# A change to a kernel

A Trainium2 kernel in raw Bass. Each change is traced through the code before it is run; then its result is given, and at the end why.

## The inputs

From the reference program:

~~~python
kernel_name = 'mk_hybrid_d1_jaxref_r8_1a0be8'
~~~

The reference program's inputs, by name, type and shape:

~~~text
L0_attn_a_x: float32 [8, 512, 128]
L0_attn_a_w_qkv: float32 [384, 128]
L0_attn_a_w_gated: float32 [128, 128]
L0_attn_a_w_proj: float32 [128, 128]
L0_attn_a_gn_weight: float32 [128]
L0_attn_a_gn_bias: float32 [128]
L0_attn_b_log_dt: float32 [128, 1]
L0_attn_b_log_A_real: float32 [128, 16]
L0_attn_b_A_imag: float32 [128, 16]
L0_attn_b_B: float32 [128, 16, 2]
L0_attn_b_C: float32 [128, 16, 2]
L0_attn_b_D: float32 [128]
L0_ffn_router_w: float32 [128, 4]
L0_ffn_router_b: float32 [4]
L0_ffn_w1: float32 [4, 128, 512]
L0_ffn_w3: float32 [4, 128, 512]
L0_ffn_w2: float32 [4, 512, 128]
~~~

## The kernel

This version passes the check below. Parts that the changes do not touch are left out, as marked.

~~~python
from contextlib import ExitStack
import numpy as np
import concourse.bass as bass
from concourse import mybir
F32 = mybir.dt.float32
F32R = mybir.dt.float32r
ALU = mybir.AluOpType
ACT = mybir.ActivationFunctionType
AX_X = mybir.AxisListType.X
P = 128
B, T, C = 8, 512, 128
NC = T // P
H, HD = 16, 8
HG = 4
E, F = 4, 512
FC = F // P
NCH = E * FC
NS = 16
EPS = 1e-5
PER_TURN = (28, 54, 38)
BEHIND = 3
LATE, PARTS = 16 * 5, 16 * 6
# ... lines 23 to 48 left out
    def __init__(self, eng, sem):
        self.eng, self.sem, self.base, self.k, self.loops = eng, sem, 0, 0, 0
    def did(self, ins):
        ins.then_inc(self.sem, 1)
        self.k += 1
    def link(self, ins):
        self.did(ins)
        self.wait()
    def wait(self, back=0):
        self.eng.wait_ge(self.sem, self.base + self.k - back)
def steps(eng, own, first, step, last):
    first()
    if own is None:
        with eng.Fori(0, (B - 2) // 2) as j:
            step(2 * j + 1, 1)
            step(2 * j + 2, 0)
    else:
        k0, per = own.k, PER_TURN[own.loops]
        with eng.Fori(0, (B - 2) // 2) as j:
            own.base, own.k = k0 + j * per, 0
            step(2 * j + 1, 1)
            step(2 * j + 2, 0)
            assert own.k == per, own.k
        own.base, own.k = 0, k0 + (B - 2) // 2 * per
        own.loops += 1
    last()
def build(nc, x, w5, wv, wp, gn, log_dt, log_a, a_im, bc, cc, dd, rw, rb, w1, w3, w2,
          rope, causal, same_head, head_mean, onehot, ident, lower, out):
    ctx = ExitStack()
    with ctx:
        def sem(name):
            return ctx.enter_context(nc.semaphore(name))
        def alloc(stack, name, shape, dt=F32):
            return stack.enter_context(nc.sbuf_tensor(name, shape, dt))
        bank = [ctx.enter_context(nc.psum_tensor(f"bank{i}", [P, 512], F32)) for i in range(8)]
        gate_rows = nc.dram_tensor("gate_rows", (2, 2, P * NC * E), F32, kind="Internal").ap()
        X = alloc(ctx, "X", [P, B, NC, C])
        W1 = [alloc(ctx, f"W1{s}", [P, E, F], F32R) for s in ("hi", "lo")]
        W3 = [alloc(ctx, f"W3{s}", [P, E, F], F32R) for s in ("hi", "lo")]
        ID = alloc(ctx, "ID", [P, P])
# ... lines 89 to 95 left out
        RW = alloc(ctx, "RW", [P, P])
        RB = alloc(ctx, "RB", [P, 1, E])
        LG = alloc(ctx, "LG", [P, NC, E])
        LD = alloc(ctx, "LD", [P, NC, E])
        LE = alloc(ctx, "LE", [P, NC, E])
        mx = alloc(ctx, "mx", [P, NC])
        GT = alloc(ctx, "GT", [P, NC, E, E])
        EQ = alloc(ctx, "EQ", [P, NC, E, E])
        LOWER = alloc(ctx, "LOWER", [P, NC, E, E])
# ... lines 105 to 107 left out
        G = alloc(ctx, "G", [P, NC, E])
        EULER = alloc(ctx, "EULER", [P, NS])
        xs = [[alloc(ctx, f"x{s}0", [P, T], F32R) for s in ("hi", "lo")]]
        GB = [alloc(ctx, "GB0", [P, T, E])]
        att = ExitStack()
        with att:
            QE = [alloc(att, f"QE{i}", [P, H, T]) for i in range(2)]
# ... lines 115 to 117 left out
            RP = alloc(att, "RP", [P, 4, T])
            CAUS = alloc(att, "CAUS", [P, HG, P])
            SAME = alloc(att, "SAME", [P, P])
            HMEAN = alloc(att, "HMEAN", [P, P])
            ONEHOT = alloc(att, "ONEHOT", [P, H])
            GN = alloc(att, "GN", [P, 2])
# ... lines 124 to 126 left out
            V = [alloc(att, f"V{i}", [P, NC, C]) for i in range(2)]
            VE = [alloc(att, f"VE{i}", [P, NC, HG, C]) for i in range(2)]
            PR = alloc(att, "PR", [P, 8, HG, P])
            t1 = alloc(att, "t1", [P, T])
            t2 = alloc(att, "t2", [P, T])
            SG = [alloc(att, f"SG{i}", [P, T]) for i in range(2)]
# ... lines 133 to 145 left out
        DD = alloc(ctx, "DD", [P, 1])
        DT = alloc(ctx, "DT", [P, 1])
        L2 = alloc(ctx, "L2", [P, B, 2, NS])
        tmp = alloc(ctx, "tmp", [P, B, 2, NS])
        K = alloc(ctx, "K", [P, B])
# ... lines 151 to 157 left out
        XT = alloc(ctx, "XT", [P, B, T])
        DK = alloc(ctx, "DK", [P, B, P])
# ... lines 160 to 166 left out
        half_set, zero_set, ve_zero, euler_set = (
            sem("half_set"), sem("zero_set"), sem("ve_zero"), sem("euler_set"))
        w_hi, w_lo = ([sem(f"w_{s}{i}") for i in range(3)] for s in ("hi", "lo"))
        dve_own, pool_own = sem("dve_own"), sem("pool_own")
        a_ve, a_rs, a_xn = sem("a_variance"), sem("a_rstd"), sem("a_normed")
        KINDS = {"T": 1, "q": 1, "k": 1, "v": 1, "kt": 1, "gn": 0, "proj": 0, "qs": 0, "ks": 0, "g": 0}
# ... lines 173 to 177 left out
        sc_ready, sc_copied, p_dve, p_pool, pv_done = (
            sem("sc_ready"), sem("sc_copied"), sem("p_dve"), sem("p_pool"), sem("pv_done"))
        st_ready, st_sb, y_sb = sem("st_ready"), sem("st_sb"), sem("y_sb")
        gm_ready, gv_ready, gr_ready, og_ready, x1_done = (
            sem("gm_ready"), sem("gv_ready"), sem("gr_ready"), sem("og_ready"), sem("x1_done"))
# ... lines 183 to 189 left out
        def read_of(kind, m):
            return {"T": (xnT_ready, m + 1), "v": (v_ready, 5 * m + 5), "kt": (ktok_ready, m + 1),
                    "q": (rope_done, 4 * m + 1), "qs": (rope_done, 4 * m + 2),
                    "k": (rope_done, 4 * m + 3), "ks": (rope_done, 4 * m + 4),
                    "g": (sg_ready, m + 1), "gn": (gn_read, m + 1), "proj": (x1_done, m + 1)}[kind]
# ... lines 195 to 209 left out
        def ready_for(eng, kind, m):
            eng.wait_ge(made[kind], m + 1)
            return bank[6 + KINDS[kind]]
        def wait_apart(eng, semaphore, value):
            if not isinstance(value, int):
                value = eng.to_reg(value)
                eng.wait_ge(x_first, 16)
            eng.wait_ge(semaphore, value)
        def batch(m):
            return X[:, m:m + 1] if isinstance(m, int) else X[:, bass.ds(m, 1)]
        def tiles(m):
            return [batch(m)[:, 0, c, :] for c in range(NC)]
        def beside(k, *parts):
            for part in parts:
                if k in part:
                    part[k]()
        def begun(i, n):
            return not (isinstance(i, int) and i < n)
# ... lines 228 to 253 left out
            def gates_out(g, p):
                sp.wait_ge(mix["gates"], g + 1)
                row = gate_rows[0, p]
                sp.dma_start(row.rearrange("(c q e) -> q c e", c=NC, e=E), G[:])\
                    .then_inc(mix["gst"], 16)
                sp.wait_ge(mix["gst"], 16 * (g + 1))
                sp.dma_start(GB[p][:].rearrange("q t e -> q (t e)"),
                             row.partition_broadcast(P)).then_inc(mix["gld"], 16)
            def s4d_parts():
                sp.wait_ge(sc_ready, 16 * B)
                parts = ((DT[:], log_dt), (rows[:, 0], log_a), (rows[:, 1], a_im),
                         (BC4[:, 0:2], bc), (BC4[:, 2:4], cc),
                         (DD[:], dd.rearrange("(h o) -> h o", o=1)))
                for dst, src in parts:
                    sp.dma_start(dst, src).then_inc(par_in, 16)
                assert 16 * len(parts) == PARTS
# ... lines 270 to 281 left out
        def _(pe):
            def front_T(m, p):
                pe.wait_ge(a_xn, m + 1)
                ps = free_for(pe, "T", m)
                for c in range(NC):
                    mm = pe.transpose(ps[:, c * P:(c + 1) * P], xn[:, c, :], ID[:])
                mm.then_inc(made["T"], 1)
            def project(kind, i, m, p):
                ps = free_for(pe, kind, m)
                pe.wait_ge(xnT_ready, m + 1)
                pe.matmul(ps[:], Wq5[:, i, :], xnT[:], start=True, stop=True).then_inc(made[kind], 1)
            def project_v(m, p):
                ps = free_for(pe, "v", m)
                for c in range(NC):
                    mm = pe.matmul(ps[:, c * P:(c + 1) * P], xnT[:, c * P:(c + 1) * P], Wv[:],
                                   start=True, stop=True)
                mm.then_inc(made["v"], 1)
            def front_kt(m, p):
                ps = free_for(pe, "kt", m)
                pe.wait_ge(qk_ready, 2 * m + 2)
                for c in range(NC):
                    mm = pe.transpose(ps[:, c * P:(c + 1) * P], kT[p][:, c * P:(c + 1) * P], ID[:])
                mm.then_inc(made["kt"], 1)
# ... lines 305 to 321 left out
            def state(n, p, c):
                pe.wait_ge(ktok_ready, n + 1)
                if begun(3 * n + c, 1):
                    pe.wait_ge(st_sb, 3 * n + c)
                pe.matmul(bank[5][:, 0:C], ktok[p][:, c, :], V[p][:, c, :], start=(c == 0),
                          stop=(c == 2), skip_group_check=True).then_inc(st_ready, 1)
            def mix_v(n, p, c):
                cs = slice(c * P, (c + 1) * P)
                if c == 0 and begun(n, 1):
                    pe.wait_ge(y_sb, n)
                if c:
                    pe.wait_ge(st_sb, 3 * n + c)
                    pe.matmul(bank[4][:, cs], STsb[:, c, :], qT[p][:, cs], start=True, stop=False,
                              skip_group_check=True)
                pe.wait_ge(p_dve, 12 * n + 3 * c + 3)
                pe.wait_ge(p_pool, 4 * n + c + 1)
                for i in range(HG):
                    for hg in range(HG):
                        mm = pe.matmul(bank[4][32 * hg:32 * hg + 32, cs],
                                       VE[p][:, c, i, 32 * hg:32 * hg + 32],
                                       PR[:, (4 * c + hg) % 8, i, :],
                                       start=(c == 0 and i == 0), stop=(i == HG - 1),
                                       skip_group_check=True)
                mm.then_inc(pv_done, 1)
            def group_mean(m):
                pe.wait_ge(gm_ready, m + 1)
                ps = free_for(pe, "gn", m)
                pe.matmul(ps[:, 0:2], HMEAN[:], gmv[:], start=True, stop=True).then_inc(made["gn"], 1)
            def project_out(m):
                pe.wait_ge(og_ready, m + 1)
                ps = free_for(pe, "proj", m)
                for c in range(NC):
                    mm = pe.matmul(ps[:, c * P:(c + 1) * P], og[:, c * P:(c + 1) * P], Wp[:],
                                   start=True, stop=True)
                mm.then_inc(made["proj"], 1)
            def step(n, p, extra={}, front=True, tail=True):
                q = 1 - p
                for s in range(16):
                    scores(n, p, s)
                    if s in (4, 7, 10):
                        state(n, p, s // 3 - 1)
                    if s == 1 and tail:
                        mix_v(n - 1, q, 3)
                    if s == 4 and tail:
                        group_mean(n - 1)
                    if s == 5:
                        if front:
                            front_T(n + 1, q)
                        mix_v(n, p, 0)
                    if s == 8 and tail:
                        project_out(n - 1)
                    if s == 9:
                        mix_v(n, p, 1)
                    if s == 13:
                        mix_v(n, p, 2)
                    if front:
                        for at, kind, i in ((7, "q", 0), (9, "qs", 1), (10, "k", 2), (11, "ks", 3),
                                            (13, "g", 4)):
                            if s == at:
                                project(kind, i, n + 1, q)
                        if s == 12:
                            project_v(n + 1, q)
                        if s == 14:
                            front_kt(n + 1, q)
                    beside(s, extra)
            def tile_T(g):
                pe.wait_ge(mix["xn"], g + 1)
                if begun(g, 1):
                    pe.wait_ge(mix["lr"], g)
                for c in range(NC):
                    mm = pe.transpose(bank[7][:, c * P:(c + 1) * P], xn[:, c, :], ID[:])
                mm.then_inc(mix["T"], 1)
            def logits(g):
                pe.wait_ge(mix["xT"], g + 1)
                pe.wait_ge(mix["hx"], g + 1)
                for c in range(NC):
                    mm = pe.matmul(bank[7][:, c * P:(c + 1) * P], xnT[:, c * P:(c + 1) * P],
                                   RW[:], start=True, stop=True)
                mm.then_inc(mix["lg"], 1)
            def split_product(ps, w, cols, v, start, stop):
                for a, (i, j) in enumerate(((0, 0), (0, 1), (1, 0))):
                    mm = pe.matmul(ps[:], w[i][cols], v[j][:], start=(start and a == 0),
                                   stop=(stop and a == 2))
                return mm
            def up(g, p, k):
                e, m = divmod(k, FC)
                cols = (slice(None), e, slice(m * P, (m + 1) * P))
                i = NCH * g + k
                if begun(i, 2):
                    pe.wait_ge(mix["sa"], i - 1)
                split_product(bank[k % 2], W1, cols, xs[p], True, True).then_inc(mix["a"], 1)
                if begun(i, 2):
                    pe.wait_ge(mix["h"], i - 1)
                split_product(bank[2 + k % 2], W3, cols, xs[p], True, True).then_inc(mix["b"], 1)
            def down(g, k):
                e, m = divmod(k, FC)
                if m == 0 and begun(4 * g + e, 2):
                    pe.wait_ge(mix["og"], 4 * g + e - 1)
                pe.wait_ge(mix["lo"], NCH * g + k + 1)
                mm = split_product(bank[4 + e % 2], W2, (slice(None), k, slice(None)), hs[k % 4],
                                   m == 0, m == FC - 1)
                if m == FC - 1:
                    mm.then_inc(mix["o"], 1)
            def tile_back(g):
                pe.wait_ge(mix["os"], g + 1)
                for c in range(NC):
                    mm = pe.transpose(bank[6][:, c * P:(c + 1) * P],
                                      oacc[:, c * P:(c + 1) * P], ID[:])
                mm.then_inc(mix["ob"], 1)
            def turn(b):
                pe.wait_ge(s_xn, b + 1)
                pe.wait_ge(mix["lr"], b + 3)
                for c in range(NC):
                    mm = pe.transpose(bank[7][:, c * P:(c + 1) * P], xns[:, c, :], ID[:])
                mm.then_inc(s_T, 1)
            def convolve(b):
                pe.wait_ge(s_xT, b + 1)
                pe.wait_ge(dk_ready, b + 1)
                pe.wait_ge(mix["xd"], B - 2 if b < 2 else B - 1 if b < B - 2 else B)
                if b:
                    pe.wait_ge(x3_done, b)
                for c in range(NC):
                    cs = slice(c * P, (c + 1) * P)
                    for l in range(b + 1):
                        mm = pe.matmul(bank[6][:, cs], XT[:, b - l, cs], DK[:, l, :],
                                       start=(l == 0), stop=(l == b))
                mm.then_inc(s_y, 1)
            def front_at(g, later=0):
                return {7 + later: lambda: tile_T(g), 10 + later: lambda: logits(g)}
            def tail_at(g):
                return {0: lambda: down(g, NCH - 3), 1: lambda: down(g, NCH - 2),
                        2: lambda: down(g, NCH - 1), 5: lambda: tile_back(g)}
            def turn_at(b):
                return {14: lambda: turn(b)}
            def mixture_step(g, p, *others):
                pe.wait_ge(mix["lx"], g + 1)
                for k in range(NCH):
                    up(g, p, k)
                    if k >= BEHIND:
                        down(g, k - BEHIND)
                    beside(k, *others)
            def first_step(n, p):
                mixture_step(n, p, tail_at(n - 1), front_at(n + 1), turn_at(n - 1))
            def second_step(n, p):
                mixture_step(B + n, p, tail_at(B + n - 1), front_at(B + n + 1),
                             {4: lambda: pe.wait_ge(x3_done, B)})
            pe.wait_ge(att_in, 32)
            front_T(0, 0)
            for kind, i in (("q", 0), ("qs", 1), ("k", 2), ("ks", 3)):
                project(kind, i, 0, 0)
            pe.wait_ge(rope_in, 48)
            project_v(0, 0)
            project("g", 4, 0, 0)
            front_kt(0, 0)
            pe.wait_ge(ve_zero, 2)
            pe.wait_ge(v_ready, 5)
            pe.wait_ge(late_in, LATE)
            pe.wait_ge(zero_set, 5)
            steps(pe, None, lambda: step(0, 0, tail=False), step, lambda: step(
                B - 1, 1, {5: lambda: tile_T(0), 9: lambda: logits(0)}, front=False))
            pe.wait_ge(p_dve, 3 * NC * B)
            pe.wait_ge(w_lo[0], 1)
            pe.wait_ge(w_lo[1], 1)
            steps(pe, None, lambda: mixture_step(0, 0, front_at(1), {
                0: lambda: mix_v(B - 1, 1, 3), 2: lambda: (
                    group_mean(B - 1), pe.wait_ge(w_lo[2], 1), pe.wait_ge(y_sb, B)),
                6: lambda: project_out(B - 1)}), first_step,
                lambda: mixture_step(B - 1, 1, {
                    1: lambda: convolve(0), 3: lambda: convolve(1),
                    5: lambda: pe.wait_ge(x3_done, 2), 8: lambda: convolve(2),
                    10: lambda: convolve(3), 12: lambda: convolve(4), 14: lambda: convolve(5)},
                    tail_at(B - 2), front_at(B, 1), turn_at(B - 2)))
            steps(pe, None, lambda: mixture_step(B, 0, tail_at(B - 1), front_at(B + 1), {
                10: lambda: convolve(B - 2), 14: lambda: turn(B - 1),
                15: lambda: convolve(B - 1)}), second_step,
                lambda: mixture_step(2 * B - 1, 1, tail_at(2 * B - 2)))
            for k in (0, 1, 2, 5):
                tail_at(2 * B - 1)[k]()
        @block.scalar
        def _(act):
            def spread(m, p, k):
                hg, i = divmod(k, 3)
                h = 4 * hg + (0, 2, 3)[i]
                if k == 0:
                    act.wait_ge(qk_ready, 2 * m + 1)
                nc.scalar.activation(QE[p][:, h, :], qT[p][:], ACT.Copy,
                                     scale=ONEHOT[:, h:h + 1]).then_inc(qe_act, 1)
            def copy_T(m):
                ps = ready_for(act, "T", m)
                nc.scalar.activation(xnT[:], ps[:], ACT.Copy).then_inc(xnT_ready, 1)
            def copy_v(m, p):
                ps = ready_for(act, "v", m)
                nc.scalar.activation(V[p][:].rearrange("p c h -> p (c h)"), ps[:], ACT.Copy)\
                    .then_inc(v_ready, 1)
                pv = ps[:].rearrange("p (c g i d) -> p c g i d", c=NC, g=HG, i=HG)
                vv = VE[p][:].rearrange("p c i (g j d) -> p c i g j d", g=HG, j=HG)
                for i in range(HG):
                    nc.scalar.activation(vv[:, :, i, :, i, :], pv[:, :, :, i, :], ACT.Copy)\
                        .then_inc(v_ready, 1)
            def gate(m, p):
                ps = ready_for(act, "g", m)
                nc.scalar.activation(SG[p][:], ps[:], ACT.Silu).then_inc(sg_ready, 1)
            def copy_kt(m, p):
                ps = ready_for(act, "kt", m)
                nc.scalar.activation(ktok[p][:].rearrange("p c h -> p (c h)"), ps[:], ACT.Copy)\
                    .then_inc(ktok_ready, 1)
            def copy_scores(n, c):
                k = 4 * n + c
                if begun(k, 2):
                    act.wait_ge(pv_done, k - 1)
                act.wait_ge(sc_ready, 16 * n + 4 * c + 4)
                nc.scalar.activation(PR[:, (4 * c + 3) % 8].rearrange("p i t -> p (i t)"), bank[3][:],
                                     ACT.Copy).then_inc(sc_copied, 1)
            def read_y(m):
                act.wait_ge(pv_done, 4 * m + 4)
                nc.scalar.activation(Ysb[:], bank[4][:], ACT.Copy).then_inc(y_sb, 1)
            def step(n, p, extra={}, front=True, tail=True):
                q = 1 - p
                if tail:
                    read_y(n - 1)
                copy_scores(n, 0)
                if front:
                    copy_T(n + 1)
                beside(0, extra)
                copy_scores(n, 1)
                beside(1, extra)
                if front:
                    for k in range(3):
                        spread(n + 1, q, k)
                copy_scores(n, 2)
                beside(2, extra)
                if front:
                    for k in range(3, 6):
                        spread(n + 1, q, k)
                    copy_v(n + 1, q)
                    gate(n + 1, q)
                copy_scores(n, 3)
                if front:
                    for k in range(6, 12):
                        spread(n + 1, q, k)
                    copy_kt(n + 1, q)
            def first():
                copy_T(0)
                for k in range(12):
                    spread(0, 0, k)
                    if k == 2:
                        copy_v(0, 0)
                        gate(0, 0)
                        copy_kt(0, 0)
                step(0, 0, tail=False)
            def high(i, dst, raw):
                act.wait_ge(w_in[i], 16)
                nc.scalar.activation(dst[0][:], raw, ACT.Copy).then_inc(w_hi[i], 1)
            def mixture_front(g, p):
                act.wait_ge(mix["T"], g + 1)
                if begun(g, 1):
                    act.wait_ge(mix["lx"], g)
                    act.wait_ge(mix["lg"], g)
                nc.scalar.activation(xnT[:], bank[7][:], ACT.Copy).then_inc(mix["xT"], 1)
                if begun(g, 2):
                    act.wait_ge(mix["b"], NCH * (g - 1))
                nc.scalar.activation(xs[p][0][:], bank[7][:], ACT.Copy).then_inc(mix["hx"], 1)
            def hidden_high(g, k):
                act.wait_ge(mix["h"], NCH * g + k + 1)
                nc.scalar.activation(hs[k % 4][0][:], hf[k % 2][:], ACT.Copy)\
                    .then_inc(mix["hi"], 1)
            def turned(b):
                act.wait_ge(s_T, b + 1)
                dst = XT[:, b, :] if isinstance(b, int) else (
                    XT[:, bass.ds(b, 1), :].rearrange("p o t -> p (o t)"))
                nc.scalar.activation(dst, bank[7][:], ACT.Copy).then_inc(s_xT, 1)
            def diagonal(l):
                act.wait_ge(k_ready, 1)
                nc.scalar.activation(DK[:, l, :], ID[:], ACT.Copy, scale=K[:, l:l + 1])\
                    .then_inc(dk_ready, 1)
            def front_at(g, p, later=0):
                return {8 + later: lambda: mixture_front(g, p)}
            def tail_at(g):
                return {0: lambda: hidden_high(g, NCH - 1)}
            def turn_at(b):
                return {15: lambda: turned(b)}
            def mixture_step(g, p, *others):
                for k in range(NCH):
                    i = NCH * g + k
                    act.wait_ge(mix["a"], i + 1)
                    if begun(i, 2):
                        act.wait_ge(mix["h"], i - 1)
                    nc.scalar.activation(sa[k % 2][:], bank[k % 2][:], ACT.Silu)\
                        .then_inc(mix["sa"], 1)
                    if k:
                        hidden_high(g, k - 1)
                    beside(k, *others)
            def first_step(n, p):
                mixture_step(n, p, tail_at(n - 1), front_at(n + 1, 1 - p), turn_at(n - 1))
            def second_step(n, p):
                mixture_step(B + n, p, tail_at(B + n - 1), front_at(B + n + 1, 1 - p))
            act.wait_ge(rope_in, 48)
            act.wait_ge(ve_zero, 2)
            steps(act, None, first, step, lambda: step(B - 1, 1, {
                0: lambda: high(0, W1, W1raw), 1: lambda: (high(1, W3, W3raw), mixture_front(0, 0)),
                2: lambda: high(2, W2, W2raw)}, front=False))
            read_y(B - 1)
            steps(act, None, lambda: mixture_step(0, 0, front_at(1, 1)), first_step,
                  lambda: mixture_step(B - 1, 1, tail_at(B - 2), front_at(B, 0, 1), turn_at(B - 2),
                                       {k: lambda k=k: diagonal(k) for k in range(B)}))
            steps(act, None, lambda: mixture_step(B, 0, tail_at(B - 1), front_at(B + 1, 1), {
                15: lambda: turned(B - 1)}), second_step,
                lambda: mixture_step(2 * B - 1, 1, tail_at(2 * B - 2)))
            tail_at(2 * B - 1)[0]()
        @block.vector
        def _(dve):
            own = Own(dve, dve_own)
            tt, ts, stt = nc.vector.tensor_tensor, nc.vector.tensor_scalar, nc.vector.scalar_tensor_tensor
            def norm_stats(src, st, mv_, ve, ready):
                for c in range(NC):
                    own.did(nc.vector.bn_stats(st[:, c, :], src[c]))
                wait_apart(dve, dve_own, own.base + own.k)
                for c in range(NC):
                    own.did(nc.vector.bn_aggr(mv_[:, c, :], st[:, c, :]))
                own.wait()
                ts(ve, mv_[:, :, 1], EPS, None, ALU.add).then_inc(ready, 1)
            def norm_apply(dst, src, mv_, rs, done):
                for c in range(NC):
                    a = ts(dst[:, c, :], src[c], mv_[:, c, 0:1], rs[:, c:c + 1],
                           ALU.subtract, ALU.mult)
                a.then_inc(done, 1)
            def a_stats(m):
                if isinstance(m, int):
                    dve.wait_ge(*[(x_first, 16), (x_second, 16)][m])
                norm_stats(tiles(m), stats, mv, veps[:], a_ve)
            def a_apply(m):
                dve.wait_ge(a_rs, m + 1)
                if begun(m, 1):
                    dve.wait_ge(made["T"], m)
                norm_apply(xn, tiles(m), mv, rstd, a_xn)
            def rope_half(m, p, kind, i, dst):
                ps = ready_for(dve, kind, m)
                if kind == "q" and begun(m, 2):
                    dve.wait_ge(og_ready, m - 1)
                if kind == "k":
                    dve.wait_ge(qk_ready, 2 * m + 1)
                tt(dst[:], ps[:], RP[:, i, :], ALU.mult).then_inc(rope_done, 1)
            def rope_add(m, dst, i):
                dve.wait_ge(rope_done, 4 * m + 2 * i + 2)
                tt(dst[:], t1[:], t2[:], ALU.add).then_inc(qk_ready, 1)
            def mask(n, p, s):
                c, hg = divmod(s, HG)
                if hg == 3:
                    return
                if hg == 0 and begun(4 * n + c, 2):
                    dve.wait_ge(pv_done, 4 * n + c - 1)
                dve.wait_ge(sc_ready, 16 * n + s + 1)
                tt(PR[:, s % 8], bank[hg][:].rearrange("p (i t) -> p i t", i=HG), CAUS[:],
                   ALU.mult).then_inc(p_dve, 1)
            def state(n, p, c):
                dve.wait_ge(st_ready, 3 * n + c)
                if begun(n, 1):
                    dve.wait_ge(pv_done, 4 * (n - 1) + c + 1)
                tt(STsb[:, c, :], bank[5][:, 0:C], SAME[:], ALU.mult).then_inc(st_sb, 1)
            def group_a(m):
                dve.wait_ge(y_sb, m + 1)
                own.did(nc.vector.bn_stats(gs6[:], Ysb[:]))
                wait_apart(dve, dve_own, own.base + own.k)
                own.link(nc.vector.bn_aggr(gmv[:], gs6[:]))
                stt(out=gmv[:, 1:2], in0=gmv[:, 0:1], scalar=gmv[:, 0:1], in1=gmv[:, 1:2],
                    op0=ALU.mult, op1=ALU.add).then_inc(gm_ready, 1)
            def group_b(m):
                ps = ready_for(dve, "gn", m)
                nc.vector.tensor_copy(gst[:], ps[:, 0:2]).then_inc(gn_read, 1)
                dve.wait_ge(gn_read, m + 1)
                own.link(stt(out=gsm[:, 0:1], in0=gst[:, 0:1], scalar=gst[:, 0:1], in1=gst[:, 1:2],
                             op0=ALU.mult, op1=ALU.subtract))
                ts(gsm[:, 1:2], gsm[:, 0:1], -1.0, EPS, ALU.mult, ALU.add).then_inc(gv_ready, 1)
            def group_c(m, p):
                dve.wait_ge(gr_ready, m + 1)
                own.link(tt(gsm[:, 3:4], gsm[:, 2:3], GN[:, 0:1], ALU.mult))
                own.link(stt(out=gsm[:, 4:5], in0=gst[:, 0:1], scalar=gsm[:, 3:4], in1=GN[:, 1:2],
                             op0=ALU.mult, op1=ALU.subtract))
                dve.wait_ge(sg_ready, m + 1)
                own.link(ts(t1[:], Ysb[:], gsm[:, 3:4], gsm[:, 4:5], ALU.mult, ALU.subtract))
                tt(og[:], t1[:], SG[p][:], ALU.mult).then_inc(og_ready, 1)
            def add_to_x(m, ps, done):
                xb = batch(m).rearrange("p o c h -> p (o c h)")
                tt(xb, ps[:], xb, ALU.add).then_inc(done, 1)
            def residual(m):
                add_to_x(m, ready_for(dve, "proj", m), x1_done)
            def step(n, p, extra={}, front=True, tail=True):
                q = 1 - p
                for s in range(16):
                    mask(n, p, s)
                    if s == 0 and front:
                        a_stats(n + 1)
                    if s in (5, 8, 11):
                        state(n, p, s // 3)
                    if s == 2 and tail:
                        group_a(n - 1)
                    if s == 3 and front:
                        a_apply(n + 1)
                    if s == 5 and tail:
                        group_b(n - 1)
                    if s == 6 and tail:
                        group_c(n - 1, q)
                    if s == 8 and tail:
                        residual(n - 1)
                    if front:
                        if s == 7:
                            rope_half(n + 1, q, "q", 0, t1)
                        if s == 9:
                            rope_half(n + 1, q, "qs", 1, t2)
                            rope_add(n + 1, qT[q], 0)
                        if s == 10:
                            rope_half(n + 1, q, "k", 2, t1)
                        if s == 11:
                            rope_half(n + 1, q, "ks", 3, t2)
                            rope_add(n + 1, kT[q], 1)
                    beside(s, extra)
            def first():
                a_stats(0)
                a_apply(0)
                dve.wait_ge(rope_in, 48)
                rope_half(0, 0, "q", 0, t1)
                rope_half(0, 0, "qs", 1, t2)
                rope_add(0, qT[0], 0)
                rope_half(0, 0, "k", 2, t1)
                rope_half(0, 0, "ks", 3, t2)
                rope_add(0, kT[0], 1)
                dve.wait_ge(late_in, LATE)
                step(0, 0, tail=False)
                dve.wait_ge(x_rest, 16 * (B - 2))
            def low_part(i, dst, raw):
                dve.wait_ge(w_hi[i], 1)
                tt(dst[1][:], raw, dst[0][:].bitcast(F32), ALU.subtract).then_inc(w_lo[i], 1)
            def m_stats(g, b):
                norm_stats(tiles(b), stats, mv, veps[:], mix["ve"])
            def m_normed(g, b):
                dve.wait_ge(mix["rs"], g + 1)
                if begun(g, 1):
                    dve.wait_ge(mix["T"], g)
                norm_apply(xn, tiles(b), mv, rstd, mix["xn"])
            def s_normed(b):
                dve.wait_ge(s_rs, b + 1)
                dve.wait_ge(mix["T"], b + 3)
                norm_apply(xns, tiles(b), smv, srs, s_xn)
            def low_x(g, p):
                dve.wait_ge(mix["hx"], g + 1)
                tt(xs[p][1][:], xnT[:], xs[p][0][:].bitcast(F32), ALU.subtract)\
                    .then_inc(mix["lx"], 1)
            def route_a(g):
                dve.wait_ge(mix["lg"], g + 1)
                tt(LG[:], bank[7][:].rearrange("p (c e) -> p c e", c=NC)[:, :, 0:E],
                   RB[:].to_broadcast([P, NC, E]), ALU.add).then_inc(mix["lr"], 1)
            def route_b(g):
                dve.wait_ge(mix["lr"], g + 1)
                own.did(nc.vector.tensor_reduce(mx[:], LG[:], AX_X, ALU.max))
                lj = LG[:].unsqueeze(2).to_broadcast([P, NC, E, E])
                li = LG[:].unsqueeze(3).to_broadcast([P, NC, E, E])
                own.did(tt(GT[:], lj, li, ALU.is_gt))
                own.did(tt(EQ[:], lj, li, ALU.is_equal))
            def route_c(g):
                own.wait()
                tt(LD[:], LG[:], mx[:].unsqueeze(2).to_broadcast([P, NC, E]), ALU.subtract)\
                    .then_inc(mix["ld"], 1)
                own.did(tt(EQ[:], EQ[:], LOWER[:], ALU.mult))
            def route_d():
                own.wait()
                own.did(tt(GT[:], GT[:], EQ[:], ALU.add))
            def route_e():
                own.wait()
                own.did(nc.vector.tensor_reduce(rank[:], GT[:], AX_X, ALU.add))
            def route_f(g):
                own.wait()
                dve.wait_ge(mix["le"], g + 1)
                own.did(stt(out=pm[:], in0=rank[:], scalar=1.5, in1=LE[:],
                            op0=ALU.is_lt, op1=ALU.mult))
            def route_g(g):
                own.wait()
                own.link(nc.vector.tensor_reduce(smr[:], pm[:], AX_X, ALU.add))
                own.link(nc.vector.reciprocal(smr[:], smr[:]))
                if begun(g, 1):
                    dve.wait_ge(mix["gst"], 16 * g)
                tt(G[:], pm[:], smr[:].unsqueeze(2).to_broadcast([P, NC, E]), ALU.mult)\
                    .then_inc(mix["gates"], 1)
            def hidden(g, k):
                i = NCH * g + k
                dve.wait_ge(mix["sa"], i + 1)
                dve.wait_ge(mix["b"], i + 1)
                if begun(i, 2):
                    dve.wait_ge(mix["lo"], i - 1)
                tt(hf[k % 2][:], bank[2 + k % 2][:], sa[k % 2][:], ALU.mult)\
                    .then_inc(mix["h"], 1)
            def low(g, k):
                dve.wait_ge(mix["hi"], NCH * g + k + 1)
                tt(hs[k % 4][1][:], hf[k % 2][:], hs[k % 4][0][:].bitcast(F32), ALU.subtract)\
                    .then_inc(mix["lo"], 1)
            def gated(g, p, e):
                if e == 0:
                    dve.wait_ge(mix["gld"], 16 * (g + 1))
                    if begun(g, 1):
                        dve.wait_ge(mix["ob"], g)
                o = 4 * g + e
                dve.wait_ge(mix["o"], o + 1)
                dst = oacc if e == 0 else otmp
                tt(dst[:], bank[4 + e % 2][:], GB[p][:, :, e], ALU.mult).then_inc(mix["og"], 1)
                dve.wait_ge(mix["og"], o + 1)
                if e:
                    a = tt(oacc[:], oacc[:], otmp[:], ALU.add)
                    if e == E - 1:
                        a.then_inc(mix["os"], 1)
                    else:
                        own.did(a)
            def m_residual(g, b):
                dve.wait_ge(mix["ob"], g + 1)
                add_to_x(b, bank[6], mix["xd"])
            def s_stats(b):
                wait_apart(dve, mix["xd"], b + 1)
                norm_stats(tiles(b), sst, smv, sve[:], s_ve)
            def s_residual(b):
                dve.wait_ge(s_y, b + 1)
                add_to_x(b, bank[6], x3_done)
            def front_at(g, b, p, later=0):
                return {1 + 2 * later: lambda: m_stats(g, b), 4 + later: lambda: m_normed(g, b),
                        9 + later: lambda: low_x(g, p), 12 + later: lambda: route_a(g),
                        13 + later: lambda: route_b(g), 14 + later: lambda: route_c(g)}
            def gates_at(g):
                return {0: lambda: (route_d(), route_e()), 1: lambda: route_f(g),
                        2: lambda: route_g(g)}
            def tail_at(g, b, p):
                return {0: lambda: low(g, NCH - 1), 3: lambda: gated(g, p, E - 1),
                        6: lambda: m_residual(g, b)}
            def turn_at(b):
                return {8: lambda: s_stats(b), 10: lambda: s_normed(b)}
            def mixture_step(g, p, *others):
                for k in range(NCH):
                    hidden(g, k)
                    if k:
                        low(g, k - 1)
                    if k in (7, 11, 15):
                        gated(g, p, k // 4 - 1)
                    beside(k, gates_at(g), *others)
            def first_step(n, p):
                q = 1 - p
                mixture_step(n, p, tail_at(n - 1, n - 1, q), front_at(n + 1, n + 1, q),
                             turn_at(n - 1))
            def second_step(n, p):
                q = 1 - p
                mixture_step(B + n, p, tail_at(B + n - 1, n - 1, q),
                             front_at(B + n + 1, n + 1, q))
            nc.vector.memset(half[:], -0.5).then_inc(half_set, 1)
            nc.vector.memset(RW[:], 0.0).then_inc(zero_set, 1)
            for i in range(HG):
                nc.vector.memset(bank[i][:], 0.0).then_inc(zero_set, 1)
            steps(dve, own, first, step, lambda: step(B - 1, 1, {
                0: lambda: m_stats(0, 0), 3: lambda: m_normed(0, 0), 8: lambda: low_part(1, W3, W3raw),
                10: lambda: (low_x(0, 0), dve.wait_ge(ffn_in, 48)), 11: lambda: route_a(0),
                12: lambda: route_b(0), 13: lambda: route_c(0)}, front=False))
            low_part(2, W2, W2raw)
            steps(dve, own, lambda: mixture_step(0, 0, front_at(1, 1, 1), {
                0: lambda: group_a(B - 1), 3: lambda: group_b(B - 1),
                5: lambda: group_c(B - 1, 1), 7: lambda: residual(B - 1)}), first_step,
                lambda: mixture_step(B - 1, 1, {2: lambda: s_residual(0)},
                                     tail_at(B - 2, B - 2, 0), front_at(B, 0, 0, 1), turn_at(B - 2), {
                    4: lambda: s_residual(1), 9: lambda: s_residual(2), 11: lambda: s_residual(3),
                    13: lambda: s_residual(4), 15: lambda: s_residual(5)}))
            steps(dve, own, lambda: mixture_step(B, 0, tail_at(B - 1, B - 1, 1),
                                                 front_at(B + 1, 1, 1), {
                11: lambda: s_residual(B - 2), 7: lambda: s_stats(B - 1), 10: lambda: s_normed(B - 1),
                15: lambda: s_residual(B - 1)}), second_step,
                lambda: mixture_step(2 * B - 1, 1, tail_at(2 * B - 2, B - 2, 0)))
            tail = tail_at(2 * B - 1, B - 1, 1)
            for k in (0, 3, 6):
                tail[k]()
        @block.gpsimd
        def _(pool):
            own = Own(pool, pool_own)
            tt, ts = nc.gpsimd.tensor_tensor, nc.gpsimd.tensor_scalar
            def spread(m, p, hg):
                h = 4 * hg + 1
                if hg == 0:
                    wait_apart(pool, qk_ready, 2 * m + 1)
                ts(QE[p][:, h, :], qT[p][:], ONEHOT[:, h:h + 1], None, ALU.mult).then_inc(qe_pool, 1)
            def inverse_root(ready, k, out_, in_, n, done):
                pool.wait_ge(ready, k + 1)
                tt(out_, in_, half[:, 0:n], ALU.pow).then_inc(done, 1)
            def mask(n, c):
                pool.wait_ge(sc_copied, 4 * n + c + 1)
                pr = PR[:, (4 * c + 3) % 8]
                tt(pr, pr, CAUS[:], ALU.mult).then_inc(p_pool, 1)
            def layer_root(m):
                inverse_root(a_ve, m, rstd[:], veps[:], NC, a_rs)
            def group_root(m):
                inverse_root(gv_ready, m, gsm[:, 2:3], gsm[:, 1:2], 1, gr_ready)
            def step(n, p, extra={}, front=True, tail=True):
                if front:
                    layer_root(n + 1)
                mask(n, 0)
                if tail:
                    group_root(n - 1)
                beside(0, extra)
                mask(n, 1)
                beside(1, extra)
                for c in (2, 3):
                    if front:
                        spread(n + 1, 1 - p, 2 * c - 4)
                    mask(n, c)
                    beside(c, extra)
                    if front:
                        spread(n + 1, 1 - p, 2 * c - 3)
            def first():
                layer_root(0)
                for hg in range(HG):
                    spread(0, 0, hg)
                pool.wait_ge(late_in, LATE)
                step(0, 0, tail=False)
            def kernel_terms():
                pool.wait_ge(par_in, PARTS)
                free = [2]
                def new():
                    free[0] += 1
                    return rows[:, free[0] - 1, :]
                def mul(a, b):
                    o = new()
                    own.link(tt(o, a, b, ALU.mult))
                    return o
                def add(a, b, op=ALU.add, o=None):
                    o = new() if o is None else o
                    own.link(tt(o, a, b, op))
                    return o
                def lin(a, m, c):
                    o = new()
                    own.link(ts(o, a, m, c, ALU.mult, ALU.add))
                    return o
                def exp(a):
                    o = new()
                    own.link(tt(o, EULER[:], a, ALU.pow))
                    return o
                ld = new()
                own.link(nc.gpsimd.tensor_copy(ld, DT[:].to_broadcast([P, NS])))
                dt_ = exp(ld)
                zr = lin(mul(dt_, exp(rows[:, 0, :])), -0.5, 0.0)
                zi = lin(mul(dt_, rows[:, 1, :]), 0.5, 0.0)
                one = lin(zr, -1.0, 1.0)
                zi2 = mul(zi, zi)
                den = add(mul(one, one), zi2)
                minus = lin(zr, 0.0, -1.0)
                iden = new()
                own.link(tt(iden, den, minus, ALU.pow))
                ar = mul(add(lin(mul(zr, zr), -1.0, 1.0), zi2, ALU.subtract), iden)
                ai = mul(lin(zi, 2.0, 0.0), iden)
                br, bi, cr, ci = (BC4[:, i] for i in range(4))
                pr_ = add(mul(br, cr), mul(bi, ci), ALU.subtract)
                pi_ = add(mul(br, ci), mul(bi, cr))
                w = lin(mul(dt_, iden), 0.5, 0.0)
                er, ei = mul(w, one), mul(w, zi)
                add(mul(pr_, er), mul(pi_, ei), ALU.subtract, L2[:, 0, 0, :])
                add(mul(pr_, ei), mul(pi_, er), ALU.add, L2[:, 0, 1, :])
                return ar, ai, add, mul, lin
            def kernel_powers(re, im, add, mul, lin):
                for k in range(3):
                    n = 1 << k
                    low, high = L2[:, 0:n], L2[:, n:2 * n]
                    rv, iv = (v.unsqueeze(1).to_broadcast([P, n, NS]) for v in (re, im))
                    u, v = tmp[:, 0:n, 0, :], tmp[:, 0:n, 1, :]
                    own.did(tt(u, low[:, :, 1, :], iv, ALU.mult))
                    own.did(tt(v, low[:, :, 1, :], rv, ALU.mult))
                    own.did(tt(high[:, :, 0, :], low[:, :, 0, :], rv, ALU.mult))
                    own.link(tt(high[:, :, 1, :], low[:, :, 0, :], iv, ALU.mult))
                    own.did(tt(high[:, :, 0, :], high[:, :, 0, :], u, ALU.subtract))
                    own.link(tt(high[:, :, 1, :], high[:, :, 1, :], v, ALU.add))
                    if k < 2:
                        re, im = (add(mul(re, re), mul(im, im), ALU.subtract),
                                  lin(mul(re, im), 2.0, 0.0))
                w = NS // 2
                while w:
                    own.link(tt(L2[:, :, 0, 0:w], L2[:, :, 0, 0:w], L2[:, :, 0, w:2 * w], ALU.add))
                    w //= 2
                own.did(tt(K[:, 0:1], L2[:, 0, 0, 0:1], DD[:], ALU.add))
                nc.gpsimd.tensor_copy(K[:, 1:B], L2[:, 1:B, 0, 0]).then_inc(k_ready, 1)
            def m_root(g):
                inverse_root(mix["ve"], g, rstd[:], veps[:], NC, mix["rs"])
            def s_root(b):
                inverse_root(s_ve, b, srs[:], sve[:], NC, s_rs)
            def low_part(i, dst, raw):
                pool.wait_ge(w_hi[i], 1)
                tt(dst[1][:], raw, dst[0][:].bitcast(F32), ALU.subtract).then_inc(w_lo[i], 1)
            def exps(g):
                pool.wait_ge(mix["ld"], g + 1)
                e16 = EULER[:, 0:NC * E].rearrange("p (c e) -> p c e", e=E)
                tt(LE[:], e16, LD[:], ALU.pow).then_inc(mix["le"], 1)
            def first_step(n, p):
                m_root(n + 1)
                s_root(n - 1)
                exps(n + 1)
            def second_step(n, p):
                m_root(B + n + 1)
                exps(B + n + 1)
            pool.wait_ge(half_set, 1)
            for v in VE:
                nc.gpsimd.memset(v[:], 0.0).then_inc(ve_zero, 1)
            nc.gpsimd.memset(EULER[:], float(np.e)).then_inc(euler_set, 1)
            pool.wait_ge(euler_set, 1)
            pool.wait_ge(rope_in, 48)
            def last():
                m_root(0)
                step(B - 1, 1, {1: lambda: low_part(0, W1, W1raw), 3: lambda: exps(0)}, front=False)
            steps(pool, None, first, step, last)
            group_root(B - 1)
            m_root(1)
            terms = kernel_terms()
            exps(1)
            kernel_powers(*terms)
            steps(pool, None, lambda: None, first_step, lambda: (
                m_root(B), s_root(B - 2), exps(B)))
            m_root(B + 1)
            s_root(B - 1)
            exps(B + 1)
            steps(pool, None, lambda: None, second_step, lambda: None)
def launch_arrays(inputs):
    def f(name):
        return np.ascontiguousarray(inputs[name])
    w = f("L0_attn_a_w_qkv")
    swap = np.arange(C) ^ 1
    q, k, v = w[0:C], w[C:2 * C], w[2 * C:]
    w5 = np.stack([q.T, q[swap].T, k.T, k[swap].T, f("L0_attn_a_w_gated").T], axis=1)
    arrays = {
        "x": f("L0_attn_a_x"), "w5": w5, "wv": v.T, "wp": f("L0_attn_a_w_proj").T,
        "gn": np.stack([f("L0_attn_a_gn_weight"), f("L0_attn_a_gn_bias")], axis=1),
        "log_dt": f("L0_attn_b_log_dt"), "log_a": f("L0_attn_b_log_A_real"), "a_im": f("L0_attn_b_A_imag"),
        "bc": f("L0_attn_b_B").transpose(0, 2, 1), "cc": f("L0_attn_b_C").transpose(0, 2, 1), "dd": f("L0_attn_b_D"),
        "rw": f("L0_ffn_router_w"), "rb": f("L0_ffn_router_b"),
        "w1": f("L0_ffn_w1"), "w3": f("L0_ffn_w3"), "w2": f("L0_ffn_w2"),
    }
    arrays |= constants()
    return {n: np.ascontiguousarray(a) for n, a in arrays.items()}
def kernel(**inputs):
    import concourse.bacc as bacc
    from concourse.bass_utils import run_bass_kernel_spmd
    nc = bacc.Bacc("TRN2", target_bir_lowering=False, num_devices=1)
    arrays = launch_arrays(inputs)
    args = [nc.dram_tensor(n, a.shape, mybir.dt.from_np(a.dtype), kind="ExternalInput").ap()
            for n, a in arrays.items()]
    out = nc.dram_tensor("out", (B, T, C), F32, kind="ExternalOutput").ap()
    build(nc, *args, out)
    return run_bass_kernel_spmd(nc, [arrays], core_ids=[0]).results[0]["out"]
~~~

## The check

Each version is built for the chip and then run in the instruction-level simulator with its race detector on. The run must end, and the outputs must be finite and agree with the reference within bounds. A version can fail by a data race, a semaphore race, a deadlock, NaN or inf, wrong values, a read of memory that it has not written, or a refusal by the build. The simulator fills memory that was never written with NaN and refuses most reads of bytes that still belong to an earlier tile.

## Change 1, to the kernel above

~~~diff
--- before.py
+++ after.py
@@ -484,8 +484,8 @@
             pe.wait_ge(w_lo[1], 1)
             steps(pe, None, lambda: mixture_step(0, 0, front_at(1), {
                 0: lambda: mix_v(B - 1, 1, 3), 2: lambda: (
-                    group_mean(B - 1), pe.wait_ge(w_lo[2], 1), pe.wait_ge(y_sb, B)),
-                6: lambda: project_out(B - 1)}), first_step,
+                    pe.wait_ge(w_lo[2], 1), pe.wait_ge(y_sb, B)),
+                3: lambda: group_mean(B - 1), 8: lambda: project_out(B - 1)}), first_step,
                 lambda: mixture_step(B - 1, 1, {
                     1: lambda: convolve(0), 3: lambda: convolve(1),
                     5: lambda: pe.wait_ge(x3_done, 2), 8: lambda: convolve(2),
@@ -876,8 +876,8 @@
                 12: lambda: route_b(0), 13: lambda: route_c(0)}, front=False))
             low_part(2, W2, W2raw)
             steps(dve, own, lambda: mixture_step(0, 0, front_at(1, 1, 1), {
-                0: lambda: group_a(B - 1), 3: lambda: group_b(B - 1),
-                5: lambda: group_c(B - 1, 1), 7: lambda: residual(B - 1)}), first_step,
+                0: lambda: group_a(B - 1), 4: lambda: group_b(B - 1),
+                6: lambda: group_c(B - 1, 1), 9: lambda: residual(B - 1)}), first_step,
                 lambda: mixture_step(B - 1, 1, {2: lambda: s_residual(0)},
                                      tail_at(B - 2, B - 2, 0), front_at(B, 0, 0, 1), turn_at(B - 2), {
                     4: lambda: s_residual(1), 9: lambda: s_residual(2), 11: lambda: s_residual(3),
~~~

### Trace

1. The hunks, all inside `mixture_step(0, 0, ...)`, with B = 8.
- Hunk 1 (PE): `group_mean(7)` moves from k=2 to k=3 and `project_out(7)` from k=6 to k=8. The waits on `w_lo[2]` and `y_sb` stay at k=2. It touches bank[6] (KINDS gn and proj = 0), `gm_ready`, `og_ready`, `made["gn"]` and `made["proj"]`.
- Hunk 2 (DVE): `group_b(7)` moves 3→4, `group_c(7, 1)` 5→6, `residual(7)` 7→9. It touches bank[6], gst, gsm, t1, og, X[:, 7], `gn_read`, `gv_ready`, `og_ready`, `x1_done` and `dve_own`.

2. PE order after the change. `beside` runs the parts in argument order, after up(k) and down(k-3).
- k=0: mix_v(7,1,3). k=2: the two waits. k=3: up(3), down(0), group_mean(7). k=7: tile_T(1). k=8: up(8), down(5), project_out(7). k=10: logits(1).

DVE order:
- k=0: route_d/e, group_a. k=1: route_f, m_stats(1,1). k=2: route_g.
- k=4: hidden(4), low(3), m_normed(1,1), group_b. k=6: group_c. k=7: gated(0,0,0).
- k=9: hidden(9), low(8), low_x(1,1), residual(7).

3. Does down(0,0), now ahead of group_mean, overwrite bank[4] before `read_y(7)` has copied it? `pe.wait_ge(y_sb, B)` at k=2 still precedes it, and the Copy in `read_y` itself increments `y_sb`. W2's low half is covered by `pe.wait_ge(w_lo[2], 1)` at the same place.

4. Is there a cycle at group_mean/group_b?
- group_mean waits `gm_ready >= 8`, given by group_a at DVE k=0. That needs `y_sb >= 8`, from `read_y(7)` after mix_v at PE k=0.
- down(0) waits `mix["lo"] >= 1`, from low(0,0) at DVE k=1.
- group_b waits `made["gn"] >= 8`. Ahead of it, hidden(0,4) needs `mix["b"] >= 5` from up(4), which follows group_mean on PE.
- up(4) waits `sa >= 3` and `h >= 3` (hidden(2)), all earlier. No cycle forms.

5. Pool order: `group_root(7)`, `m_root(1)`, `kernel_terms()`, `exps(1)`. group_root(7) waits `gv_ready >= 8`, which the last `ts` of group_b(7) increments. m_root(1) comes after it on the same queue and increments `mix["rs"]` from 1 (m_root(0), in `last()`) to 2.

6. Who waits for `mix["rs"] >= 2`? `m_normed(1, 1)` begins with `dve.wait_ge(mix["rs"], g + 1)`, with g = 1.
- It sits at key `4 + later` = 4 of `front_at(1, 1, 1)` (g=1, b=1, p=1, later=0).
- The call is `beside(k, gates_at(g), *others)`, and others are `front_at(1, 1, 1)` followed by the changed dict. At k=4 m_normed is therefore emitted first and group_b second.
- Before the change group_b stood at k=3, ahead of m_normed, so `gv_ready` could reach 8 in time.

7. Follow the chain with counts.
- `gv_ready` is incremented only in group_b. Calls for m = 0..6 come from the tails of attention steps 1..7, giving 7.
- DVE stops in m_normed(1,1) at `mix["rs"] >= 2`, with value 1.
- Pool stops in group_root(7) at `pool.wait_ge(ready, k + 1)`, that is `gv_ready >= 8`, with value 7.
- The eighth increment lies behind DVE's wait, and the second `rs` increment lies behind Pool's wait. Each wait holds the later instructions of its own stream.
- Only m_root increments `mix["rs"]` in the printed lines. The cycle is closed on every schedule.

8. Could a fault come before the stall? Up to k=4 the DVE stream only loses group_b at k=3.
- group_b's `own.link` moves, but `own.k` is counted at emission and the total in `first` is unchanged. The PER_TURN assertions concern the loop bodies, which the diff does not touch.
- PE runs group_mean into bank[6], reading gmv after `gm_ready >= 8`, which follows the stt write of gmv.
- PE then stalls at up(6), which waits `h >= 5`. That is met by hidden(4), so the stall comes at down(4) at k=7, waiting `lo >= 5` for low(0,4) at DVE k=5, or earlier at up(7) on `h >= 6`.
- The constants, `free_for` and `scores` are left out, and nothing here rests on them.

9. Remaining places, never reached.
- group_c at k=6 waits `gr_ready >= 8` and feeds `og_ready >= 8` to project_out at PE k=8.
- residual at DVE k=9 waits `made["proj"] >= 8`, which PE gives before up(9).
- tile_T(1) at PE k=7 needs `mix["xn"] >= 2` from m_normed, which is part of the stalled chain.
- These orderings hold on their own and add no earlier fault.

10. Weighing. The certain fault is the DVE–Pool cycle of steps 5 to 7: m_normed(1,1) waits for m_root(1), which is queued behind group_root(7), which waits for group_b(7), now queued behind m_normed(1,1). No race or refusal was found ahead of it, and no operand is new. The forecast is a deadlock at k=4 of the first mixture step.

Verdict before the run: it deadlocks (chance of passing: 2 in 100).

### Result

The version deadlocked.

~~~text
DeadlockException: Deadlock detected!
simulate(): machine quiescent with 30 timeline(s) still parked — deadlock:
  core 0 I-1265: parked on SemWait { wait: SyncWait { sync_type: semaphore, id: 185, ant_name: Some("m_h"), wait_mode: sem_ge_imm, wait_value: Some(6), wait_reg: None }, receive_overhead_ns: 29 }
  core 0 I-3577: parked on SemWait { wait: SyncWait { sync_type: semaphore, id: 185, ant_name: Some("m_h"), wait_mode: sem_ge_imm, wait_value: Some(6), wait_reg: None }, receive_overhead_ns: 8 }
  core 0 I-5112: parked on SemWait { wait: SyncWait { sync_type: semaphore, id: 169, ant_name: Some("m_rs"), wait_mode: sem_ge_imm, wait_value: Some(2), wait_reg: None }, receive_overhead_ns: 11 }
  core 0 I-7001: parked on SemWait { wait: SyncWait { sync_type: semaphore, id: 154, ant_name: Some("gv_ready"), wait_mode: sem_ge_imm, wait_value: Some(8), wait_reg: None }, receive_overhead_ns: 35 }
[cut]
~~~

## Trying a fix

Steps 6 and 7 found this: `m_rs` waits for 2 in `m_normed(1, 1)`, `gv_ready` for 8 in `group_root(B - 1)`; the two `m_h` waits for 6 follow from the DVE stall. The key 4 of `group_b` set it off; it must be emitted before `m_normed` there.

~~~diff
--- before.py
+++ after.py
@@ -876,7 +876,7 @@
                 12: lambda: route_b(0), 13: lambda: route_c(0)}, front=False))
             low_part(2, W2, W2raw)
-            steps(dve, own, lambda: mixture_step(0, 0, front_at(1, 1, 1), {
+            steps(dve, own, lambda: mixture_step(0, 0, {
                 0: lambda: group_a(B - 1), 4: lambda: group_b(B - 1),
-                6: lambda: group_c(B - 1, 1), 9: lambda: residual(B - 1)}), first_step,
+                6: lambda: group_c(B - 1, 1), 9: lambda: residual(B - 1)}, front_at(1, 1, 1)), first_step,
                 lambda: mixture_step(B - 1, 1, {2: lambda: s_residual(0)},
                                      tail_at(B - 2, B - 2, 0), front_at(B, 0, 0, 1), turn_at(B - 2), {
~~~

With the dict first, `group_b` raises `gv_ready` to 8 before DVE waits on `rs`, so Pool passes `group_root` and reaches `m_root(1)`. At k=9 `residual` now precedes `low_x`; its `proj` wait is met from PE k=8, whose needs end at DVE k=6. Own counts are unchanged. The remaining risk is the left-out layout: `project_out` now follows `tile_T(1)`, so `og` or `Wp` could share bytes with `xs[1]`; that looks unlikely. Chance of passing: 86 in 100.

The patched version passed the check.

The run confirms that emitting the dict's parts before `front_at(1, 1, 1)` ends the stall; the patched version was not run on a chip. The patch cures the fault and keeps the new keys. It gives up issuing `m_normed` and `low_x` ahead of `group_b` and `residual` in their shared slots. The forecast's worry over `og` and `Wp` was a guess at left-out lines. Pool's order of `group_root(B - 1)` and `m_root(1)` is another place to mend.

## Why change 1 failed

The deciding rule comes from the code: `beside` runs its parts in argument order, and each engine runs its own stream in order. Before the change, key 3 put `group_b` ahead of `m_normed`, and that protected the same order on GpSimd.

A chip would hang too (not run): the Trainium skill, in "Debugging Trainium Hangs", names unsatisfiable semaphore waits as a cause of hangs.

The trace in hindsight. Steps 5 to 7 decided it, and they hold: the message shows both waits of the cycle, and the patched version passed once `group_b` was emitted first at key 4. Step 8 says falsely that TensorE stalls at `up(6)`; its next sentence takes that back, since `hidden(4)` meets that wait. Step 8 then left two places open for the TensorE stall. One of the two `m_h` waits for 6 fits `up(0, 0, 7)`, which is emitted before `down(0, 4)`, and the other fits ScalarE's `hidden_high(0, 5)`; the message does not name the engines, so the match is likely. Step 8's statement that TensorE runs `group_mean` rested on the left-out `free_for`, and a stall as late as that wait is consistent with it. The step's closing remark that nothing there rests on the left-out lines is therefore false for that statement; the cycle itself does not need them.

To carry over. When a producer moves to a later slot of a hand-scheduled stream, list the waits now emitted ahead of it, including those sharing its slot by argument order. Check that none of them is met by an instruction queued on another engine behind a consumer of the moved producer.
